# A change to a kernel

A Trainium2 kernel in Tile for eight cores. Each change is traced through the code before it is run; then its result is given, and at the end why.

## The inputs

From the reference program:

~~~python
kernel_name = 'mk_macaron_d1_jaxref_r8_72aaf0'
_drawn_inputs = setup_float32
def setup_float32(seed: int=0):
    np.random.seed(seed)
    _w = jnp.asarray
    def _L0_attn_setup():
        import jax, jax.numpy as jnp
        import numpy as np
        N_HEADS = 16
        ROPE_BASE = 10000.0
        def _rope(x):
            B, L, H, Dh = x.shape
            half = Dh // 2
            inv_freq = 1.0 / ROPE_BASE ** (jnp.arange(0, half, dtype=jnp.float32) / half)
            ang = jnp.arange(L, dtype=jnp.float32)[:, None] * inv_freq[None, :]
            cos = jnp.concatenate([jnp.cos(ang), jnp.cos(ang)], axis=-1).astype(x.dtype)
            sin = jnp.concatenate([jnp.sin(ang), jnp.sin(ang)], axis=-1).astype(x.dtype)
            cos = cos[None, :, None, :]
            sin = sin[None, :, None, :]
            x1, x2 = (x[..., :half], x[..., half:])
            rot = jnp.concatenate([-x2, x1], axis=-1)
            return x * cos + rot * sin
        key = jax.random.key(0)
        k1, k2, k3 = jax.random.split(key, 3)
        B, L, D = (2, 256, 128)
        x = jax.random.normal(k1, (B, L, D), dtype=jnp.float32)
        w_qkv = jax.random.normal(k2, (3 * D, D), dtype=jnp.float32) * D ** (-0.5)
        w_out = jax.random.normal(k3, (D, D), dtype=jnp.float32) * D ** (-0.5)
        return {'x': x, 'w_qkv': w_qkv, 'w_out': w_out}
    _L0_attn_in = _L0_attn_setup()
    def _L0_ffn_setup():
        import jax, jax.numpy as jnp
        import numpy as np
        B, S, D, E, F = (2, 256, 128, 14, 256)
        key = jax.random.key(0)
        k = jax.random.split(key, 4)
        h = jax.random.normal(k[0], (B, S, D), dtype=jnp.float32)
        router_w = jax.random.normal(k[1], (D, E), dtype=jnp.float32) * 0.02
        w1 = jax.random.uniform(k[2], (E, D, F), dtype=jnp.float32, minval=-1.0, maxval=1.0) * float(np.sqrt(6.0 / D))
        w2 = jax.random.uniform(k[3], (E, F, D), dtype=jnp.float32, minval=-1.0, maxval=1.0) * float(np.sqrt(6.0 / F))
        b1 = jnp.zeros((E, F), dtype=jnp.float32)
        b2 = jnp.zeros((E, D), dtype=jnp.float32)
        return {'h': h, 'router_w': router_w, 'w1': w1, 'b1': b1, 'w2': w2, 'b2': b2}
    _L0_ffn_in = _L0_ffn_setup()
    _d = {'L0_attn_x': _L0_attn_in['x'], 'L0_attn_w_qkv': _L0_attn_in['w_qkv'], 'L0_attn_w_out': _L0_attn_in['w_out'], 'L0_ffn_router_w': _L0_ffn_in['router_w'], 'L0_ffn_w1': _L0_ffn_in['w1'], 'L0_ffn_b1': _L0_ffn_in['b1'], 'L0_ffn_w2': _L0_ffn_in['w2'], 'L0_ffn_b2': _L0_ffn_in['b2']}
    _x0 = _d['L0_attn_x']
    _d['L0_attn_x'] = jax.random.normal(jax.random.fold_in(jax.random.key(0), 1), (4, 1024, 128), dtype=_x0.dtype)
    del _x0
    return _d
def setup_float32(seed=0):
    import zlib
    import numpy as np
    out = dict(_drawn_inputs(seed))
    spreads = {'L0_ffn_b1': (0.0, 0.711), 'L0_ffn_b2': (0.0, 0.684)}
    factors = {}
    for name, (base, spread) in spreads.items():
        noise = np.random.default_rng([zlib.crc32(name.encode()), seed]).standard_normal(out[name].shape)
        drawn = base * np.exp(spread * noise) if base else spread * noise
        out[name] = jnp.asarray(drawn.astype(out[name].dtype))
    for name, factor in factors.items():
        out[name] = (out[name] * factor).astype(out[name].dtype)
    return out
def setup_inputs():
    return {k: jnp.asarray(v).astype(jnp.bfloat16) for k, v in setup_float32(0).items()}
~~~

## The kernel

This version passes the check below.

~~~python
from functools import partial
import numpy as np
import ml_dtypes
import concourse.tile as tile
from concourse import mybir
import concourse.bass as bass
from concourse.libnrt import (
    PhysicalAddress,
    get_dma_mask_from_physical,
    logical_to_physical_core_id,
)
BF = mybir.dt.bfloat16
F32 = mybir.dt.float32
U32 = mybir.dt.uint32
AF = mybir.ActivationFunctionType
OP = mybir.AluOpType
ENG = mybir.EngineType
NE = 14
SCALE = 8.0 ** -0.5
def input_shard_spec():
    return {"L0_attn_x": (("core_a", "core_b"), "hbm", None)}
def _tables():
    p = np.arange(128)
    d = p % 8
    inv = 1.0 / 10000.0 ** (np.arange(4, dtype=np.float32) / 4.0)
    ang = np.arange(1024, dtype=np.float32)[:, None] * inv[None, :].astype(np.float32)
    perm = (4 * np.arange(128)[None, :] + np.arange(4)[:, None]).reshape(-1)
    perm = np.concatenate([perm, 512 + perm])
    c, s = np.cos(ang)[perm], np.sin(ang)[perm]
    cos = c[:, d % 4].T
    sin = s[:, d % 4].T
    tab = np.zeros((2, 128, 1024), np.float32)
    for h in range(2):
        tab[h, :, :512] = cos[:, h * 512 : h * 512 + 512]
        tab[h, :, 512:] = sin[:, h * 512 : h * 512 + 512]
    cf = np.zeros((128, 160), np.float32)
    cf[:, :14] = np.arange(14)[None, :]
    for j in range(4):
        cf[:, 14 + j] = ((p % 32) // 8 == j).astype(np.float32)
    cf[:, 18:22] = -0.5
    cf[:, 22] = np.e
    cf[:, 32:160] = np.eye(128)
    cb = np.eye(128).astype(np.float32)
    sel = np.zeros((NE, NE, 128), np.float32)
    for e in range(NE):
        sel[e, e, :] = 1.0
    bf = ml_dtypes.bfloat16
    blob = np.concatenate([cf.view(bf), cb.astype(bf)], axis=1)
    return tab.astype(bf), blob, sel.astype(bf)
def kernel(tc, ins, outs):
    nc = tc.nc
    x_in, out = ins["L0_attn_x"], outs[0]
    tab_np, cb_np, sel_np = _tables()
    tab_d = nc.inline_tensor(tab_np, name="rope_tab")
    cb_d = nc.inline_tensor(cb_np, name="const_bf16")
    sel_d = nc.inline_tensor(sel_np, name="const_sel")
    pid = nc.sync.partition_id()
    with (
        tc.sbuf_pool(name="const", bufs=1) as cp,
        tc.sbuf_pool(name="work", bufs=2) as wp,
        tc.sbuf_pool(name="probs", bufs=6) as prp,
        tc.psum_pool(name="ps", bufs=1) as pp,
    ):
        x0 = cp.tile([128, 4, 128], BF, name="x0")
        nc.sync.dma_start(out=x0[:], in_=x_in[0].rearrange("(p t) d -> p t d", t=4))
        cblob = cp.tile([128, 448], BF, name="cblob")
        nc.scalar.dma_start(out=cblob[:], in_=cb_d[:, :])
        w1 = cp.tile([128, NE, 256], BF, name="w1")
        nc.sync.dma_start(out=w1[:], in_=ins["L0_ffn_w1"][:, :, :].rearrange("e d f -> d e f"))
        rw = cp.tile([128, NE], BF, name="rw")
        nc.scalar.dma_start(out=rw[:], in_=ins["L0_ffn_router_w"][:, :])
        sel = cp.tile([NE, NE, 128], BF, name="sel")
        nc.scalar.dma_start(out=sel[:], in_=sel_d[:, :, :])
        bias = cp.tile([NE, 384], BF, name="bias")
        wq = cp.tile([128, 4, 128], BF, name="wq")
        nc.scalar.dma_start(
            out=wq[:, :3], in_=ins["L0_attn_w_qkv"][:, :].rearrange("(c p) d -> p c d", p=128)
        )
        nc.scalar.dma_start(out=wq[:, 3], in_=ins["L0_attn_w_out"][:, :])
        w2 = cp.tile([128, NE, 2, 128], BF, name="w2")
        nc.sync.dma_start(
            out=w2[:], in_=ins["L0_ffn_w2"][:, :, :].rearrange("e (p c) d -> p e c d", c=2)
        )
        tab = cp.tile([128, 1024], BF, name="tab")
        nc.sync.dma_start(
            out=tab[:], in_=tab_d[bass.ds(pid % 2, 1), :, :].rearrange("o p f -> p (o f)")
        )
        cf = cblob[:, :320].bitcast(F32)
        ident = cblob[:, 320:448]
        identf = cf[:, 32:160]
        iota = cf[:, :NE]
        neghalf = cf[:, 18:22]
        w1v = w1[:].rearrange("d e (f c) -> d e c f", c=2)
        b1v = bias[:, :256].rearrange("e (f c) -> e c f", c=2)
        b2v = bias[:, 256:]
        warm = cp.tile([128, 512], BF, name="warm")
        nc.vector.memset(warm[:], 0.0)
        def keep_warm(k, tag="acc"):
            pz = pp.tile([128, 512], F32, tag=tag, name="pz")
            for _ in range(k):
                nc.tensor.matmul(pz[:], warm[:, :128], warm[:], start=True, stop=True)
        vaug = cp.tile([128, 8, 4, 4, 32], BF, name="vaug")
        vflat = vaug[:].rearrange("p k i (w jj) c -> p k (i w) jj c", jj=2)
        nc.gpsimd.memset(vaug[:, :4], 0.0)
        nc.vector.memset(vaug[:, 4:], 0.0)
        for jj in range(2):
            nc.gpsimd.memset(vflat[:, :, :, jj, 16 * jj + 8 : 16 * jj + 9], 1.0)
        nc.gpsimd.dma_start(out=bias[:, :256], in_=ins["L0_ffn_b1"][:, :])
        nc.gpsimd.dma_start(out=bias[:, 256:], in_=ins["L0_ffn_b2"][:, :])
        wT = cp.tile([128, 6, 128], BF, name="wT")
        def prep_weights():
            pw = pp.tile([128, 4, 128], BF, tag="o", name="pw")
            for c in range(4):
                nc.tensor.transpose(pw[:, c], wq[:, c], ident)
            nc.scalar.copy(wT[:, :4], pw[:])
            for c in range(2):
                src = wT[:, c].rearrange("p (h t u) -> p h t u", t=2, u=4)
                dst = wT[:, 4 + c].rearrange("p (h t u) -> p h t u", t=2, u=4)
                nc.gpsimd.tensor_scalar(dst[:, :, 0], src[:, :, 1], -1.0, 1.0, op0=OP.mult, op1=OP.mult)
                nc.gpsimd.tensor_copy(dst[:, :, 1], src[:, :, 0])
        def layernorm(xs, T):
            st = wp.tile([128, T, 6], F32, tag=f"st{T}", name="st")
            mv = wp.tile([128, T, 2], F32, tag=f"mv{T}", name="mv")
            for t in range(T):
                nc.vector.bn_stats(st[:, t], xs[:, t])
            for t in range(T):
                nc.vector.bn_aggr(mv[:, t], st[:, t])
            ve = wp.tile([128, T], F32, tag=f"ve{T}", name="ve")
            nc.vector.tensor_scalar(ve[:], mv[:, :, 1], 1e-5, None, op0=OP.add)
            rs = wp.tile([128, T], F32, tag=f"rs{T}", name="rs")
            nc.gpsimd.tensor_tensor(rs[:], ve[:], neghalf[:, :T], op=OP.pow)
            yield
            h = wp.tile([128, T, 128], BF, tag=f"h{T}", name="h")
            for t in range(T):
                nc.vector.tensor_scalar(
                    h[:, t], xs[:, t], mv[:, t, 0:1], rs[:, t : t + 1], op0=OP.subtract, op1=OP.mult
                )
            return h
        def transposed(h, T, key):
            ps = pp.tile([128, T, 128], BF, tag="m", name="psT")
            for t in range(T):
                nc.tensor.transpose(ps[:, t], h[:, t], ident)
            hT = wp.tile([128, T * 128], BF, tag=f"hT{key}", name="hT")
            nc.vector.tensor_copy(hT[:], ps[:].rearrange("p t n -> p (t n)"))
            return hT
        def front(xs, T, use_act):
            n = T * 128
            h = yield from layernorm(xs, T)
            yield
            hT = transposed(h, T, f"f{T}")
            yield
            lg = pp.tile([128, T, 16], F32, tag="m", name="lg")
            for t in range(T):
                nc.tensor.matmul(lg[:, t, :NE], hT[:, t * 128 : t * 128 + 128], rw[:], start=True, stop=True)
            ls = wp.tile([128, T, NE], F32, tag=f"ls{T}", name="ls")
            nc.vector.tensor_copy(ls[:], lg[:, :, :NE])
            mx = wp.tile([128, T, 8], F32, tag=f"mx{T}", name="mx")
            ix = wp.tile([128, T, 8], U32, tag=f"ix{T}", name="ix")
            oh = wp.tile([128, T, NE], BF, tag=f"oh{T}", name="oh")
            for t in range(T):
                nc.vector.max(mx[:, t], ls[:, t])
            for t in range(T):
                nc.vector.max_index(ix[:, t], mx[:, t], ls[:, t])
            ixf = wp.tile([128, T], F32, tag=f"ixf{T}", name="ixf")
            nc.vector.tensor_copy(ixf[:], ix[:, :, 0])
            for t in range(T):
                nc.vector.tensor_scalar(oh[:, t], iota, ixf[:, t : t + 1], None, op0=OP.is_equal)
            yield
            po = pp.tile([NE, n], BF, tag="m", name="po")
            for t in range(T):
                nc.tensor.transpose(po[:, t * 128 : t * 128 + 128], oh[:, t], ident)
            ohT = wp.tile([NE, n], BF, tag=f"ohT{T}", name="ohT")
            nc.vector.tensor_copy(ohT[:], po[:])
            yield
            sh = wp.tile([128, T, NE], F32, tag=f"sh{T}", name="sh")
            nc.gpsimd.tensor_tensor(
                sh[:], ls[:], mx[:, :, 0:1].to_broadcast([128, T, NE]), op=OP.subtract
            )
            ex = wp.tile([128, T, NE], F32, tag=f"ex{T}", name="ex")
            if use_act:
                nc.scalar.activation(ex[:], sh[:], AF.Exp)
            else:
                nc.gpsimd.tensor_tensor(
                    ex[:], cf[:, 22:23].unsqueeze(1).to_broadcast([128, T, NE]), sh[:], op=OP.pow
                )
            return hT[:], ohT[:], ex
        def gate(ex, T):
            sm = wp.tile([128, T], F32, tag=f"sm{T}", name="sm")
            nc.vector.reduce_sum(sm[:], ex[:], axis=mybir.AxisListType.X)
            gw = wp.tile([128, T], F32, tag=f"gw{T}", name="gw")
            nc.vector.reciprocal(gw[:], sm[:])
            nc.vector.tensor_scalar(gw[:], gw[:], 0.5, None, op0=OP.mult)
            return gw
        def masks_by_dma(ohT, T):
            n = T * 128
            M = wp.tile([128, NE, n], BF, tag=f"M{T}", name="M")
            dr = tc.dram_tile([NE, n], BF)
            nc.sync.dma_start(out=dr[:, :], in_=ohT)
            nc.sync.dma_start(
                out=M[:].rearrange("p e n -> p (e n)"),
                in_=dr.rearrange("e n -> (e n)").unsqueeze(0).to_broadcast([128, NE * n]),
            )
            return M
        def moe_up(T, hT, ohT, M, hid_tag, per):
            n = T * 128
            xm = wp.tile([128, NE, n], BF, tag=f"xm{T}", name="xm")
            hid = pp.tile([128, 2, n], F32, tag=hid_tag, name="hid")
            by_pe = M is None
            if by_pe:
                M = wp.tile([128, NE, n], BF, tag=f"M{T}", name="M")
            chunks = [range(e0, min(e0 + per, NE)) for e0 in range(0, NE, per)]
            def prepare(es):
                ee = slice(es[0], es[-1] + 1)
                if by_pe:
                    pm = pp.tile([128, per, n], F32, tag="S", name="pm", bufs=2)
                    for e in es:
                        nc.tensor.matmul(pm[:, e - es[0]], sel[:, e], ohT, start=True, stop=True)
                    nc.scalar.copy(M[:, ee], pm[:, : len(es)])
                nc.vector.tensor_tensor(
                    xm[:, ee], M[:, ee], hT.unsqueeze(1).to_broadcast([128, len(es), n]), op=OP.mult
                )
            def up(es):
                for e in es:
                    for c in range(2):
                        nc.tensor.matmul(
                            hid[:, c], w1v[:, e, c], xm[:, e], start=(e == 0 and c == 0), stop=False,
                            skip_group_check=True,
                        )
            lead = 2 if by_pe else len(chunks)
            for k in range(min(lead, len(chunks))):
                prepare(chunks[k])
            if not by_pe:
                yield
            for k in range(len(chunks)):
                if k + lead < len(chunks):
                    prepare(chunks[k + lead])
                up(chunks[k])
                yield
            for c in range(2):
                nc.tensor.matmul(hid[:, c], b1v[:, c], ohT, start=False, stop=(c == 1), skip_group_check=True)
            return hid, M
        def moe_gelu(hid, T):
            g = wp.tile([128, 2, T * 128], BF, tag=f"g{T}", name="g")
            nc.scalar.activation(g[:], hid[:], AF.Gelu)
            return g
        def moe_down(xs, T, res, ohT, ex, M, g, on_act):
            n = T * 128
            gm = wp.tile([128, NE, 2, n], BF, tag=f"gm{T}", name="gm")
            po2 = pp.tile([128, n], F32, tag="o", name="po2")
            step = 2 if T == 2 else 4
            gw = None
            for e0 in range(0, NE, step):
                ne = min(step, NE - e0)
                nc.vector.tensor_tensor(
                    gm[:, e0 : e0 + ne],
                    M[:, e0 : e0 + ne].unsqueeze(2).to_broadcast([128, ne, 2, n]),
                    g[:].unsqueeze(1).to_broadcast([128, ne, 2, n]),
                    op=OP.mult,
                )
                for e in range(e0, e0 + ne):
                    for c in range(2):
                        first = e == 0 and c == 0
                        if T == 1:
                            nc.tensor.matmul(po2[:], gm[:, e, c], w2[:, e, c], start=first, stop=False)
                        else:
                            nc.tensor.matmul(po2[:], w2[:, e, c], gm[:, e, c], start=first, stop=False)
                if e0 + ne < NE:
                    yield
            gw = gate(ex, T)
            if T == 1:
                nc.tensor.matmul(po2[:], ohT, b2v, start=False, stop=True)
                nc.vector.scalar_tensor_tensor(
                    res[:, 0], po2[:], gw[:, 0:1], xs[:, 0], op0=OP.mult, op1=OP.add
                )
                return
            nc.tensor.matmul(po2[:], b2v, ohT, start=False, stop=True)
            yield
            oT = wp.tile([128, n], BF, tag=f"oT{T}", name="oT")
            if on_act:
                nc.scalar.copy(oT[:], po2[:])
            else:
                nc.vector.tensor_copy(oT[:], po2[:])
            pb = pp.tile([128, T, 128], BF, tag="m", name="pb")
            for t in range(T):
                nc.tensor.transpose(pb[:, t], oT[:, t * 128 : t * 128 + 128], ident)
            yield
            for t in range(T):
                nc.vector.scalar_tensor_tensor(
                    res[:, t], pb[:, t], gw[:, t : t + 1], xs[:, t], op0=OP.mult, op1=OP.add
                )
        def run(g):
            while True:
                try:
                    next(g)
                except StopIteration as s:
                    return s.value
        x1 = cp.tile([128, 4, 128], F32, name="x1")
        qm = cp.tile([128, 4, 512], BF, name="qm")
        kvo = [cp.tile([128, 512], BF, name=f"kvo{g}") for g in range(2)]
        kvr = [cp.tile([128, 512], BF, name=f"kvr{g}") for g in range(2)]
        def qkv(g):
            ts = slice(2 * g, 2 * g + 2)
            h2 = yield from layernorm(x1[:, ts], 2)
            hT = transposed(h2, 2, "a")
            pq = pp.tile([128, 2, 2, 256], F32, tag="S", name="pq", bufs=2)
            for rot in range(2):
                for c in range(2):
                    nc.tensor.matmul(pq[:, rot, c], wT[:, (1 - c) + 4 * rot], hT[:], start=True, stop=True)
            pv = pp.tile([128, 2, 128], F32, tag="m", name="pv")
            for t in range(2):
                nc.tensor.matmul(pv[:, t], hT[:, t * 128 : t * 128 + 128], wT[:, 2], start=True, stop=True)
            nc.scalar.copy(kvo[g][:, 256:], pv[:].rearrange("p t d -> p (t d)"))
            yield
            s = slice(g * 256, g * 256 + 256)
            cos, sin = tab[:, s], tab[:, 512 + g * 256 : 768 + g * 256]
            a = wp.tile([128, 2, 256], F32, tag="ra", name="ra")
            b = wp.tile([128, 2, 256], F32, tag="rb", name="rb")
            nc.vector.tensor_tensor(a[:], pq[:, 0], cos.unsqueeze(1).to_broadcast([128, 2, 256]), op=OP.mult)
            nc.vector.tensor_tensor(b[:], pq[:, 1], sin.unsqueeze(1).to_broadcast([128, 2, 256]), op=OP.mult)
            nc.vector.tensor_tensor(kvo[g][:, :256], a[:, 0], b[:, 0], op=OP.add)
            q = wp.tile([128, 256], BF, tag="q", name="q")
            nc.vector.tensor_tensor(q[:], a[:, 1], b[:, 1], op=OP.add)
            for j in range(4):
                nc.vector.tensor_scalar(qm[:, j, s], q[:], cf[:, 14 + j : 15 + j], None, op0=OP.mult)
        def expand_v(src, slot):
            v = src[:, 256:].rearrange("p (t iw jj d) -> p t iw jj d", t=2, iw=8, jj=2)
            for jj in range(2):
                nc.gpsimd.tensor_copy(
                    vflat[:, 2 * slot : 2 * slot + 2, :, jj, 16 * jj : 16 * jj + 8], v[:, :, :, jj]
                )
        def phys(logical):
            return PhysicalAddress.from_phys(logical_to_physical_core_id(logical))
        def hop(arm, rank):
            base = arm.logical - arm.logical % 8
            dst = phys(base + rank)
            return dst, get_dma_mask_from_physical(arm.pa.phys, dst.phys)
        def exchange(g):
            with tc.collective(
                replica_groups=[list(range(8))], shared_outs=[kvr[g][:]], sems=1, stream=f"x{g}"
            ) as cc:
                (rs,) = cc.sems
                for arm in tc.SwitchCoreId([ENG.Pool], n=128):
                    dst, mask = hop(arm, arm.logical % 8 ^ 1)
                    cc.remote_dma(
                        kvr[g][:], kvo[g][:], remote_sem=rs, pid=dst.pnc, routing_id=dst.rid,
                        dma_engine_mask=mask,
                    )
                    cc.wait_inc(rs, mask.bit_count(), acquire=[kvr[g][:]])
        def both(main, side):
            side = list(side)
            for _ in main:
                for g in list(side):
                    try:
                        next(g)
                    except StopIteration:
                        side.remove(g)
            return side
        def alternate(*gens):
            both(gens[0], gens[1:])
            for g in gens[1:]:
                run(g)
        class Result:
            def __init__(self, g):
                self.g, self.v = g, None
            def __iter__(self):
                self.v = yield from self.g
        def dummy(func):
            d = wp.tile([128, 1], F32, tag="dummy", name="dummy")
            nc.scalar.activation(d[:], cf[:, 22:23], func)
        order = tc.manual_schedule(engines={ENG.PE, ENG.Activation, ENG.DVE})
        order.__enter__()
        ts = [slice(0, 2), slice(2, 4)]
        dummy(AF.Exp)
        keep_warm(12)
        fr = [Result(front(x0[:, ts[g]], 2, True)) for g in range(2)]
        f0, f1 = (iter(f) for f in fr)
        next(f0)
        next(f1)
        next(f0)
        next(f0)
        keep_warm(3)
        next(f1)
        next(f0)
        next(f1)
        keep_warm(3)
        next(f0)
        keep_warm(2)
        next(f1)
        run(f0)
        next(f1)
        run(f1)
        dummy(AF.Gelu)
        hT0, ohT0, ex0 = fr[0].v
        hT1, ohT1, ex1 = fr[1].v
        M1 = masks_by_dma(ohT1, 2)
        hid0, M0 = run(moe_up(2, hT0, ohT0, None, "hid", 4))
        g0 = moe_gelu(hid0, 2)
        u1 = Result(moe_up(2, hT1, ohT1, M1, "acc", 2))
        i1 = iter(u1)
        for _ in range(4):
            next(i1)
        prep_weights()
        run(moe_down(x0[:, ts[0]], 2, x1[:, ts[0]], ohT0, ex0, M0, g0, True))
        def second():
            yield from i1
            hid1, _ = u1.v
            g1 = moe_gelu(hid1, 2)
            dummy(AF.Exp)
            yield from moe_down(x0[:, ts[1]], 2, x1[:, ts[1]], ohT1, ex1, M1, g1, False)
            yield from send(1)
        def send(g):
            yield from qkv(g)
            expand_v(kvo[g], 2 * g)
            exchange(g)
            expand_v(kvr[g], 2 * g + 1)
        sec = second()
        both(send(0), [sec])
        x2 = cp.tile([128, 4, 128], F32, name="x2")
        xo = cp.tile([128, 4, 128], BF, name="xo")
        kts = []
        for g in range(2):
            for src in (kvo[g], kvr[g]):
                kts += [src[:, :128], src[:, 128:256]]
        side = []
        def attention(blocks):
            pend = None
            for t0, T, done in blocks:
                QB = T * 128
                nk = 512 // QB
                qs = slice(t0 * 128, t0 * 128 + QB)
                acc = None
                for k0 in range(0, 8, nk):
                    for j in range(4):
                        pts = []
                        for ih in range(2):
                            sp = pp.tile([128, 2, nk, QB], F32, tag="S", name="sp", bufs=2)
                            for kk in range(nk):
                                for i2 in range(2):
                                    i = ih * 2 + i2
                                    r = slice(32 * i, 32 * i + 32)
                                    nc.tensor.matmul(
                                        sp[:, i2, kk], kts[k0 + kk][r], qm[r, j, qs], start=True, stop=True
                                    )
                            pt = prp.tile([128, 2, nk, QB], BF, tag="pt", name="pt")
                            nc.scalar.activation(pt[:], sp[:], AF.Exp, scale=SCALE)
                            pts.append(pt)
                            if ih == 0:
                                yield
                        if pend:
                            pend()
                        if acc is None:
                            acc = pp.tile([128, 2, QB], F32, tag="acc", name="acc")
                        pend = partial(weigh, acc, pts, k0, j, nk, t0, T, done)
                        yield
            pend()
        def weigh(acc, pts, k0, j, nk, t0, T, done):
            last = k0 + nk == 8 and j == 3
            for kk in range(nk):
                for i in range(4):
                    r = slice(32 * i, 32 * i + 32)
                    nc.tensor.matmul(
                        acc[r, j // 2], vaug[:, k0 + kk, i, j], pts[i // 2][:, i % 2, kk],
                        start=(k0 == 0 and kk == 0 and j == 0), stop=last and kk == nk - 1,
                        skip_group_check=True,
                    )
            if last:
                of = wp.tile([128, 2, T * 128], F32, tag=f"of{T}", name="of")
                nc.vector.tensor_copy(of[:], acc[:])
                side.append(chain(normalise(of, t0, T), done))
        def normalise(of, t0, T):
            for t in range(T):
                pt_ = pp.tile([128, 2, 128], F32, tag="m", name="ptT")
                for w in range(2):
                    nc.tensor.transpose(pt_[:, w], of[:, w, t * 128 : t * 128 + 128], identf)
                pt5 = pt_[:].rearrange("p w (i jj c) -> p w i jj c", i=4, jj=2)
                rc = wp.tile([128, 2, 8], F32, tag="rc", name="rc")
                nc.vector.reciprocal(rc[:], pt_[:].rearrange("p w (h c) -> p w h c", c=16)[:, :, :, 8])
                ot = wp.tile([128, 128], BF, tag="ot", name="ot")
                o5 = ot[:].rearrange("p (i w jj d) -> p i w jj d", i=4, w=2, jj=2)
                rc5 = rc[:].rearrange("p w (i jj) -> p w i jj", jj=2)
                for w in range(2):
                    nc.vector.tensor_tensor(
                        o5[:, :, w], pt5[:, w, :, :, :8],
                        rc5[:, w].unsqueeze(3).to_broadcast([128, 4, 2, 8]), op=OP.mult,
                    )
                yield
                pa = pp.tile([128, 128], BF, tag="m", name="pa")
                nc.tensor.transpose(pa[:], ot[:], ident)
                at = wp.tile([128, 128], BF, tag="at", name="at")
                nc.vector.tensor_copy(at[:], pa[:])
                yield
                pj = pp.tile([128, 128], F32, tag="m", name="pj")
                nc.tensor.matmul(pj[:], at[:], wT[:, 3], start=True, stop=True)
                nc.vector.tensor_tensor(x2[:, t0 + t], pj[:], x1[:, t0 + t], op=OP.add)
        def ffn2_up(t0, T):
            hT, ohT, ex = yield from front(x2[:, t0 : t0 + T], T, True)
            M = masks_by_dma(ohT, T)
            for _ in range(6):
                yield
            hid, _ = yield from moe_up(T, hT, ohT, M, "hid", 2 * (3 - T))
            yield
            return hid, M, ohT, ex
        def ffn2_down(t0, T, hid, M, ohT, ex):
            g = moe_gelu(hid, T)
            yield
            s = slice(t0, t0 + T)
            yield from moe_down(x2[:, s], T, xo[:, s], ohT, ex, M, g, False)
        def early():
            hid, M, ohT, ex = yield from ffn2_up(0, 2)
            yield from ffn2_down(0, 2, hid, M, ohT, ex)
            yield
            gather(0)
        def last():
            hT, ohT, ex = yield from front(x2[:, 3:4], 1, False)
            hid, M = yield from moe_up(1, hT, ohT, None, "acc", 8)
            g = moe_gelu(hid, 1)
            yield
            yield from moe_down(x2[:, 3:4], 1, xo[:, 3:4], ohT, ex, M, g, False)
        def chain(*gens):
            for g in gens:
                yield from g
        allx = [cp.tile([128, 7, 256], BF, name=f"allx{p}") for p in range(2)]
        outv = out[:, :, :].rearrange("b (h p t) d -> p (b h) (t d)", h=2, t=4)
        def gather(p):
            xof = xo[:, 2 * p : 2 * p + 2].rearrange("p t d -> p (t d)")
            cols = slice(256 * p, 256 * p + 256)
            with tc.collective(
                replica_groups=[list(range(8))], shared_outs=[allx[p][:]], sems=1, stream=f"gather{p}"
            ) as cc:
                (rs,) = cc.sems
                for arm in tc.SwitchCoreId([ENG.Pool], n=128):
                    rank = arm.logical % 8
                    if rank != 0:
                        dst, mask = hop(arm, 0)
                        cc.remote_dma(
                            allx[p][:, rank - 1], xof, remote_sem=rs, pid=dst.pnc, routing_id=dst.rid,
                            dma_engine_mask=mask,
                        )
                    else:
                        cc.wait_entry_barrier(synchronizes=[])
                        base = arm.logical
                        tot = 0
                        for r in range(1, 8):
                            tot += get_dma_mask_from_physical(phys(base + r).phys, arm.pa.phys).bit_count()
                        cc.wait_inc(rs, tot, acquire=[allx[p][:]])
            if p == 0:
                nc.gpsimd.dma_start(out=outv[:, 0, cols], in_=xof)
                nc.gpsimd.dma_start(out=outv[:, 1:8, cols], in_=allx[p][:])
            else:
                nc.sync.dma_start(out=outv[:, 0, cols], in_=xof)
                nc.sync.dma_start(out=outv[:, 1:5, cols], in_=allx[p][:, :4])
                nc.scalar.dma_start(out=outv[:, 5:8, cols], in_=allx[p][:, 4:])
        for p in range(2):
            nc.gpsimd.memset(allx[p][:], 0.0)
        mid = Result(ffn2_up(2, 1))
        side.append(sec)
        for _ in attention([(0, 2, early()), (2, 1, iter(mid)), (3, 1, last())]):
            for g in list(side):
                try:
                    next(g)
                except StopIteration:
                    side.remove(g)
        end = side.pop()
        for g in side:
            run(g)
        alternate(end, ffn2_down(2, 1, *mid.v))
        order.__exit__(None, None, None)
        gather(1)
~~~

## The check

Each version is built for the chip and then run in the instruction-level simulator with its race detector on. The run must end, and the outputs must be finite and agree with the reference within bounds. A version can fail by a data race, a semaphore race, a deadlock, NaN or inf, wrong values, a read of memory that it has not written, or a refusal by the build. The simulator fills memory that was never written with NaN and refuses most reads of bytes that still belong to an earlier tile. Tile gives a tile its slot at its first write; tiles of one tag take their slots in the order in which the code first writes them, while other ready work may be reordered; a deadlock over slots is found when the kernel is built.

## Change 1, to the kernel above

~~~diff
--- before.py
+++ after.py
@@ -103,8 +103,6 @@
         vflat = vaug[:].rearrange("p k i (w jj) c -> p k (i w) jj c", jj=2)
         nc.gpsimd.memset(vaug[:, :4], 0.0)
         nc.vector.memset(vaug[:, 4:], 0.0)
-        for jj in range(2):
-            nc.gpsimd.memset(vflat[:, :, :, jj, 16 * jj + 8 : 16 * jj + 9], 1.0)
         nc.gpsimd.dma_start(out=bias[:, :256], in_=ins["L0_ffn_b1"][:, :])
         nc.gpsimd.dma_start(out=bias[:, 256:], in_=ins["L0_ffn_b2"][:, :])
         wT = cp.tile([128, 6, 128], BF, name="wT")
@@ -235,7 +233,7 @@
                 if k + lead < len(chunks):
                     prepare(chunks[k + lead])
                 up(chunks[k])
-                yield
+                yield 1
             for c in range(2):
                 nc.tensor.matmul(hid[:, c], b1v[:, c], ohT, start=False, stop=(c == 1), skip_group_check=True)
             return hid, M
@@ -265,7 +263,7 @@
                         else:
                             nc.tensor.matmul(po2[:], w2[:, e, c], gm[:, e, c], start=first, stop=False)
                 if e0 + ne < NE:
-                    yield
+                    yield 1
             gw = gate(ex, T)
             if T == 1:
                 nc.tensor.matmul(po2[:], ohT, b2v, start=False, stop=True)
@@ -274,7 +272,7 @@
                 )
                 return
             nc.tensor.matmul(po2[:], b2v, ohT, start=False, stop=True)
-            yield
+            yield 1
             oT = wp.tile([128, n], BF, tag=f"oT{T}", name="oT")
             if on_act:
                 nc.scalar.copy(oT[:], po2[:])
@@ -371,18 +369,21 @@
         order.__enter__()
         ts = [slice(0, 2), slice(2, 4)]
         dummy(AF.Exp)
-        keep_warm(12)
+        keep_warm(9)
         fr = [Result(front(x0[:, ts[g]], 2, True)) for g in range(2)]
         f0, f1 = (iter(f) for f in fr)
         next(f0)
         next(f1)
+        for jj in range(2):
+            nc.vector.memset(vflat[:, :, :, jj, 16 * jj + 8 : 16 * jj + 9], 1.0)
         next(f0)
         next(f0)
         keep_warm(3)
         next(f1)
         next(f0)
+        keep_warm(1)
         next(f1)
-        keep_warm(3)
+        keep_warm(2)
         next(f0)
         keep_warm(2)
         next(f1)
@@ -422,6 +423,7 @@
             for src in (kvo[g], kvr[g]):
                 kts += [src[:, :128], src[:, 128:256]]
         side = []
+        load = [0]
         def attention(blocks):
             pend = None
             for t0, T, done in blocks:
@@ -434,6 +436,11 @@
                         pts = []
                         for ih in range(2):
                             sp = pp.tile([128, 2, nk, QB], F32, tag="S", name="sp", bufs=2)
+                            if load[0] < 1:
+                                nc.tensor.matmul(
+                                    sp[:, 0].rearrange("p k q -> p (k q)"), warm[:, :128], warm[:],
+                                    start=True, stop=True, skip_group_check=True,
+                                )
                             for kk in range(nk):
                                 for i2 in range(2):
                                     i = ih * 2 + i2
@@ -516,6 +523,8 @@
             g = moe_gelu(hid, 1)
             yield
             yield from moe_down(x2[:, 3:4], 1, xo[:, 3:4], ohT, ex, M, g, False)
+        def down_mid():
+            yield from ffn2_down(2, 1, *mid.v)
         def chain(*gens):
             for g in gens:
                 yield from g
@@ -550,19 +559,21 @@
                 nc.sync.dma_start(out=outv[:, 0, cols], in_=xof)
                 nc.sync.dma_start(out=outv[:, 1:5, cols], in_=allx[p][:, :4])
                 nc.scalar.dma_start(out=outv[:, 5:8, cols], in_=allx[p][:, 4:])
-        for p in range(2):
-            nc.gpsimd.memset(allx[p][:], 0.0)
+        def blank():
+            for p in range(2):
+                nc.vector.memset(allx[p][:], 0.0)
+                yield
         mid = Result(ffn2_up(2, 1))
-        side.append(sec)
+        side += [sec, blank()]
         for _ in attention([(0, 2, early()), (2, 1, iter(mid)), (3, 1, last())]):
+            load[0] = 0
             for g in list(side):
-                try:
-                    next(g)
-                except StopIteration:
-                    side.remove(g)
+                if load[0] < 1:
+                    try:
+                        load[0] += next(g) or 0
+                    except StopIteration:
+                        side.remove(g)
         end = side.pop()
-        for g in side:
-            run(g)
-        alternate(end, ffn2_down(2, 1, *mid.v))
+        alternate(end, chain(*side, down_mid()))
         order.__exit__(None, None, None)
         gather(1)
~~~

### Trace

1. Hunks in order.
   - Ones memsets of `vflat` leave gpsimd.
   - `yield 1` replaces plain `yield` in the chunk loop of `moe_up` and at two places in `moe_down`. The yield after the `pb` transposes stays plain.
   - `keep_warm` counts change (tag "acc"), and the ones memsets return on DVE after `next(f1)`.
   - A new list `load`, and an extra matmul from `warm` into `sp` (tag "S").
   - `down_mid()` wraps the last `ffn2_down`.
   - `blank()` moves the `allx` memsets to DVE as a side generator.
   - The attention loop skips later side generators once one yields 1.
   - The tail drops `for g in side: run(g)` and interleaves `chain(*side, down_mid())` with `end`.

2. Ones column. Are all bytes of `vaug` still written before `weigh` reads them? Zeros go to `vaug[:, :4]` and `vaug[:, 4:]` first; then columns 8 and 24 get 1.0 from `nc.vector.memset(vflat[:, :, :, jj, 16 * jj + 8 : 16 * jj + 9], 1.0)`. `expand_v` writes only `16 * jj : 16 * jj + 8`. DVE writing bf16 to SBUF is legal, and Tile orders the gpsimd zeros before it. Sound.

3. `keep_warm`. Each call writes a fresh "acc" tile that no one reads, with `start=True`. Only the counts differ. Closed by `nc.tensor.matmul(pz[:], warm[:, :128], warm[:], start=True, stop=True)`.

4. Extra matmul. For T=2, nk=2, QB=256: `sp[:, 0]` is 512 fp32, one 2 KiB bank; for T=1, 4×128 gives the same. Its lhsT is [128,128] and its rhs [128,512], both from the zeroed `warm`. The score matmuls then each write their region with `start=True`, overwriting it. The Trainium skill (PSUM page) says `first_mm` overwrites the elements it addresses, so the zeros leave no residue.

5. Does `sec` still finish before attention reads `kts[4]`? `i1` has 8 yields, 4 taken, 4 left; `moe_down` with T=2 gives 6+1+1; `qkv` gives 2; total 14. `both(send(0), [sec])` takes 2. `sec` stands first in `side`, so it advances in every body: yields 3..14 in bodies 1..12, end in body 13. Block 0 reaches k0=4 only after yield 16. In time.

6. `blank`. Is each `allx[p]` memset traced before `gather(p)`? `sec` yields 1 in bodies 1..9 (yields 3,4 of `moe_up`, 5..11 of `moe_down`), so `blank` first runs in body 10, again in body 11, and ends in body 12. `gather(0)` needs `early()`, not started until body 34. Ordered.

7. Now the position of `early` when attention ends. Each j gives two yields. Block 0 has 4·4·2=32, blocks 1 and 2 have 2·4·2=16 each, total 64. Block 0's last `pend` runs in block 1's first j after ih=1, before yield 34, so `early`'s chain is stepped in bodies 34..64: 31 times, since it is first in the list.
   Its yields: `normalise(of, 0, 2)` 1–4; `front` 5–9; six plain yields 10–15; `moe_up` 16, then 17–23 (value 1); 24; gelu 25; `moe_down` 26–31 (value 1), 32 after the `b2v` matmul, 33 after the `pb` transposes; 34 before `gather(0)`. After 31 steps it sits at yield 31, its last `gm` group undone.

8. `mid` is appended before yield 50. `early` gives 17–23 in bodies 50–56, 24 in 57, 25 in 58, and 26–31 in 59–64. So `mid` steps only in bodies 57 and 58: its two `normalise` yields.

9. Tail. The final `pend()` appends the chain of `last`; `end = side.pop()` takes it; `side` is [early, mid]. `both` steps `end`, then the chained side, in turn:
   - end 1: `pt_` written and read (tag "m"), yield. Side 1: last `gm` group, `b2v` matmul, yield 32.
   - end 2: `pa` written and copied out (tag "m"), yield. Side 2: `oT` copied out, then `pb = pp.tile([128, T, 128], BF, tag="m", name="pb")` and both transposes into it, yield 33.
   - end 3: `pj = pp.tile([128, 128], F32, tag="m", name="pj")`, `nc.tensor.matmul(pj[:], at[:], wT[:, 3], ...)`, then `nc.vector.tensor_tensor(x2[:, t0 + t], pj[:], ...)`, then `layernorm` up to its yield.
   - side 3: `nc.vector.scalar_tensor_tensor(res[:, t], pb[:, t], ...)`, the only readers of `pb`.

10. Can `pj` be written while `pb` lives? The pool is `tc.psum_pool(name="ps", bufs=1)` and neither tile overrides `bufs`, so "m" has one slot. `pj`'s first write needs `pb` released, which needs the two `scalar_tensor_tensor` of side 3. Those are DVE instructions traced after the `x2` add of end 3. `tc.manual_schedule(engines={ENG.PE, ENG.Activation, ENG.DVE})` is still open, so DVE keeps traced order and the add comes first. The add waits for the `pj` matmul. The chain closes: `pj` matmul → release of `pb` → side 3 on DVE → `x2` add → `pj` matmul.

11. Could the passing code have met the same pattern? There `for g in side: run(g)` finished `early` and `mid` alone, so nothing took "m" between the `pb` transposes and their readers. During attention `early` stopped at yield 31, before `pb`. In `second()`, the yield after `pb` has only attention beside it, which uses "S" and "acc"; `blank` uses no PSUM. The removed loop was what kept this slot safe.

12. Other tail places. `po2` (tag "o"): `early`'s is read by the `oT` copy in side 2, and `last`'s is first written at end 11. `down_mid` starts only after `mid` ends, so `mid.v` is set: side 4 reaches `mid`'s yield 3, side 13 its yield 12, and the rest runs after `end` is done. That "o" order holds too. `load[0] += next(g) or 0` is sound, since no generator changes `load`.

13. Weighing. The cycle over the single "m" slot follows from fixed generator counts, hence on every schedule that keeps DVE and PE in traced order, and a slot deadlock is found when the kernel is built. No other suspicion stayed open. The forecast is a deadlock over `pb` and `pj`, before any value is computed.

Verdict before the run: it deadlocks (chance of passing: 4 in 100).

### Result

The version deadlocked.

~~~text
concourse.bass_interp.DeadlockException: Deadlock detected!
Tile pj_2288 (needed by I-2289, InstMatmult from kernel.py::500) is waiting for a slot of tag 'm' of pool 'ps' (bufs=1); all of that tag's slots are held by pb_2285.
If the tiles on a line above must be live at the same time, raise bufs= for their tag or give some of them another tag.
Core 0, ins I-2290, InstTensorTensor from kernel.py::501 deadlocked waiting for instruction I-2289, InstMatmult from kernel.py::500 to complete in instruction I-2290
Core 0, ins I-2293, InstBNStats from kernel.py::123 deadlocked waiting for instruction I-2290, InstTensorTensor from kernel.py::501 to complete in instruction I-2293
Core 0, ins I-2294, InstBNStatsAggregate from kernel.py::125 deadlocked waiting for instruction I-2293, InstBNStats from kernel.py::123 to complete in instruction I-2294
Core 0, ins I-2296, InstTensorScalarPtr from kernel.py::127 deadlocked waiting for instruction I-2294, InstBNStatsAggregate from kernel.py::125 to complete in instruction I-2296
Core 0, ins I-2298, InstTensorTensor from kernel.py::129 deadlocked waiting for instruction I-2296, InstTensorScalarPtr from kernel.py::127 to complete in instruction I-2298
Core 0, ins I-2299, InstTensorScalarPtr from kernel.py::286 deadlocked waiting for instruction I-2296, InstTensorScalarPtr from kernel.py::127 to start in instruction I-2299
Core 0, ins I-2300, InstTensorScalarPtr from kernel.py::286 deadlocked waiting for instruction I-2299, InstTensorScalarPtr from kernel.py::286 to start in instruction I-2300
Core 0, ins I-2302, InstTensorScalarPtr from kernel.py::133 deadlocked waiting for instruction I-2290, InstTensorTensor from kernel.py::501 to complete in instruction I-2302
Core 0, ins I-2302, InstTensorScalarPtr from kernel.py::133 deadlocked waiting for instruction I-2294, InstBNStatsAggregate from kernel.py::125 to complete in instruction I-2302
Core 0, ins I-2302, InstTensorScalarPtr from /
~~~

## Trying a fix

Steps 9 and 10 found this fault: `pj_2288` waits for the one "m" slot held by `pb_2285`; DVE's I-2290 precedes I-2299 and I-2300, the readers of `pb`. Moving the plain yield above `pb` confines the tile to one step and keeps the tail interleaved.

~~~diff
--- before.py
+++ after.py
@@ -279,8 +279,8 @@
             else:
                 nc.vector.tensor_copy(oT[:], po2[:])
+            yield
             pb = pp.tile([128, T, 128], BF, tag="m", name="pb")
             for t in range(T):
                 nc.tensor.transpose(pb[:, t], oT[:, t * 128 : t * 128 + 128], ident)
-            yield
             for t in range(T):
                 nc.vector.scalar_tensor_tensor(
~~~

Every yield count stays, so the trace's positions hold. Side 2 now only copies `oT`; side 3 writes and reads `pb` after end 3 has read `pj`. All other "m" tiles are written and read between two yields. `last` writes "o" at end 11, after the `oT` copy, and finishes before `down_mid` starts. The remaining risk is a fault hidden by the build stop, such as around `gather(0)`, now traced among the steps of `last`, or the moved memsets. Chance of passing: 87 in 100.

The patched version passed the check.

The pass confirms that, with the yield above `pb`, the kernel builds and runs clean; no hunk was tested alone, and the patched version was not run on a chip. The patch cures the fault and keeps the interleaved tail. It gives up the point between the `pb` transposes and their readers where the other generator could add work. Draining `early` before `alternate` was the other place, at the price of part of that interleaving.

## Why change 1 failed

Two rules decide the case: a one-slot tag gives its slot to the next tile only after every reader of the last one, and DVE, listed in `tc.manual_schedule`, runs in traced order. The first comes from the message, the second from the code and the message. Before the change `for g in side: run(g)` finished `early` before `end` moved.

On a chip. The build stops while the instructions are being ordered, so no program exists and nothing reaches a chip.

The trace in hindsight. The forecast was right. Steps 9 and 10 decided it, resting on the yield counts of steps 7 and 8. Recounted: 64 attention yields, `early` stepped in bodies 34 to 64, 31 times, `mid` twice; `end` yields 13 times.

Step 3's "Only the counts differ" passes over the added call `keep_warm(1)`, which writes one more unread "acc" tile and plays no part in the deadlock.

Step 10 inferred from `engines={ENG.PE, ENG.Activation, ENG.DVE}` that DVE keeps traced order. The message bears that out: the readers of `pb` wait for earlier DVE instructions "to start". The pass of the patched version agrees with steps 2 to 6 and 12, which found no fault elsewhere.

To carry over. When a change interleaves generators that used to run alone under a manual engine order, count the yields and check that no tile of a one-slot tag is written before a yield and read after it while the other generator takes that tag and queues, on an engine kept in order, work that needs the new tile ahead of the reader or of something the reader waits for.
